# A change to a kernel

A Trainium2 kernel in raw Bass. Each change is traced through the code before it is run; then its result is given, and at the end why.

## The inputs

From the reference program:

~~~python
kernel_name = 'mk_adj_preln_d1_adj_r2_12b02e'
~~~

The reference program's inputs, by name, type and shape:

~~~text
x: float32 [8, 1024, 256]
adj: float32 [8, 1024, 1024]
L0_gnn_W1: float32 [512, 256]
L0_gnn_b1: float32 [512]
L0_gnn_gamma: float32 [512]
L0_gnn_beta: float32 [512]
L0_gnn_W2: float32 [256, 512]
L0_gnn_b2: float32 [256]
~~~

## The kernel

This version passes the check below. Parts that the changes do not touch are left out, as marked.

~~~python
from contextlib import ExitStack
import concourse.bass as bass
from concourse import mybir
ALU = mybir.AluOpType
ACT = mybir.ActivationFunctionType
RMAX = bass.bass_isa.ReduceOp.max
F32 = mybir.dt.float32
F16 = mybir.dt.float16
BF16 = mybir.dt.bfloat16
U32 = mybir.dt.uint32
P = 128
BANK = 512
HI, LO = 0, 1
H0_SCALE = 2.0 ** 8
PT_SCALE = 2.0 ** -7
W_SCALE = 2.0 ** 8
ZN_SCALE = 2.0 ** 4
XW_SCALE = 2.0 ** -7
BIAS_ROOM = 2.0 ** -8
TINY = 2.0 ** -100
LEAST = 2.0 ** -126
EXPONENT = 0x7F800000
EPS = 1e-5
class Batch:
    def __init__(self, loop, offset):
        self.loop, self.offset, self.slot = loop, offset, offset % 2
    def next(self, k):
        return Batch(self.loop, self.offset + k)
    def index(self):
        return self.loop + self.offset
    def count(self, per_batch, more):
        return self.loop * per_batch + (self.offset * per_batch + more)
def wait_reuse(eng, sem, value):
    if not (isinstance(value, int) and value <= 0):
        eng.wait_ge(sem, value)
def hypergraph_block(nc, x, adj, first_weights, w1t, b1, gamma, beta, w2t, b2, out):
    N, C, DIN = x.shape
    DH = w1t.shape[1]
    DOUT = w2t.shape[1]
    T = C // P
    DT = DIN // P
    HT_ = DH // P
    assert C == 1024 and T == 8 and DIN == DOUT == 256 and DH == BANK and N % 2 == 0 and N >= 4
    ONE = DIN
    LO_AT = DIN + 8
    HL = LO_AT + DIN
    GROUPS = 4
    GT = T // GROUPS
    QUARTERS = 4
    QT = T // QUARTERS
    X_STEPS, Z_STEPS, N_STEPS = 11, 11, 5
    EARLY_DEGREES = (3, 5)
    Z_BEHIND = 2
    ZRING = 6
    RING = 8
    BIAS_BANK, DEGREE_BANK = 7, 6
    WPARTS = 3
    CT_FIRST = 6
    PER_BATCH = 5 * T + 4
    with ExitStack() as ctx:
        def sb(name, shape, dt=F32):
            return ctx.enter_context(nc.sbuf_tensor(name, shape, dt))
        def sem(name):
            return ctx.enter_context(nc.semaphore(name))
        adj_in = sb("adj_in", [P, T, C])
        inc = sb("incidence", [P, 2, T, C], BF16)
        inc_t = sb("incidence_t", [P, 2, T, T, P], BF16)
        x_in = sb("x_in", [P, T, DIN])
        u = sb("h0_ring", [P, 2, GT, DIN])
        h0 = sb("h0_split", [P, T, HL], F16)
        res = sb("residual", [P, 2, T, DOUT])
        edge = sb("edge_means", [P, T, 2, DIN], F16)
        pt = sb("pt_split", [P, DT, 2, C], F16)
        z = sb("z", [P, T, DH])
        zt = z[:, :, :].bitcast(F16).rearrange("p t (k c) -> p t k c", c=P)
        zs = sb("z_split_ring", [P, ZRING, 2, DH], F16)
        xw = sb("xw_split", [P, T, 2, DOUT], F16)
        xf = sb("xw_ring", [P, 2, DOUT])
        w1s = sb("w1_split", [P, DT, 2, DH], F16)
        w2s = sb("w2_split", [P, HT_, 2, DOUT], F16)
        b1_row = sb("b1_row", [P, DH])
        b2_row = sb("b2_row", [P, DOUT])
        bw_row = sb("bias_w2_row", [P, DOUT])
        edge_w = sb("edge_weights", [P, C])
        junk = sb("junk", [P, C])
# ... lines 86 to 93 left out
        be = sb("edge_inverse", [P, 2, T])
        gb = sb("gamma_beta", [P, 2, HT_])
        w_col = sb("first_weight_columns", [P, WPARTS, T])
        w_part = sb("first_weight_parts", [P, T, WPARTS], BF16)
# ... lines 98 to 102 left out
        spare = xw[:, :, :, :].rearrange("p t s o -> p (t s o)").bitcast(F32)
        w2f = spare[:, 0:HT_ * DOUT].rearrange("p (h o) -> p h o", o=DOUT)
        gf = spare[:, HT_ * DOUT:2 * HT_ * DOUT].rearrange("p (h o) -> p h o", o=DOUT)
        beta_cols = zs[:, 0:2, :, :].rearrange("p r s h -> p (r s h)").bitcast(F32)[:, 0:HT_ * P].rearrange("p (t m) -> p t m", m=P)
        acc_ring = ctx.enter_context(nc.psum_tensor("acc", [P, RING, BANK], F32))
        def place(stage, b, i):
            first = isinstance(b.loop, int) and b.offset == 0
            opening = isinstance(b.loop, int) and b.offset < 2
            last = isinstance(b.loop, int) and b.offset == N - 1
            k = b.offset
            if stage == "A":
                at = (0, 2 * T + 4)[k] if opening else 8 * T + PER_BATCH * (k - 2)
            elif stage == "B":
                at = T if first else 4 * T + 4 + PER_BATCH * (k - 1)
            elif stage == "C":
                at = T + 4 if first else 6 * T + PER_BATCH * (k - 1)
            elif stage == "D":
                at = 3 * T + 4 + PER_BATCH * k - (T if last else 0)
            elif stage == "E":
                at = 5 * T + PER_BATCH * k - (T + 4 if last else 0)
            else:
                at = 7 * T + PER_BATCH * k - (2 * T + 4 if last else 0)
            return (at + i) % RING
        def bank(stage, b, i):
            return acc_ring[:, place(stage, b, i), :]
        def u_tile(b, t):
            return res[:, b.slot, t, :] if b.offset < 2 else u[:, t // GT % 2, t % GT, :]
        def u_group(b, g):
            return res[:, b.slot, GT * g:GT * (g + 1), :] if b.offset < 2 else u[:, g % 2, :, :]
        def counts(b, half):
            at = place("A", b, T // 2 * half)
            return acc_ring[:, at:at + T // 2, ONE]
        x_loaded = sem("x_loaded")
        w_loaded = sem("w_loaded")
        adj_loaded = [sem(f"adj_loaded{q}") for q in range(QUARTERS)]
        x_first = sem("x_first")
        weights_loaded = sem("weights_loaded")
        w1_loaded = sem("w1_loaded")
        rows_loaded = sem("rows_loaded")
        stored = [sem(f"stored{q}") for q in range(QUARTERS)]
        ones_set = sem("ones_set")
        max_here = sem("max_here")
        max_all = sem("max_all")
        bias_step = sem("bias_step")
        w1_scale = sem("w1_scale")
        w2_scale = sem("w2_scale")
        x_half = sem("x_half")
        z_half = sem("z_half")
        col_loaded = sem("col_loaded")
        col_step = sem("col_step")
        first_degree = sem("first_degree")
        deg_read = sem("deg_read")
        b2_loaded = sem("b2_loaded")
        res_base = sem("res_base")
        w2_loaded = sem("w2_loaded")
        beta_ready = sem("beta_ready")
        gamma_w2 = sem("gamma_w2")
        bias_done = sem("bias_done")
        bias_read = sem("bias_read")
        w_hi = sem("w_hi")
        w_ready = sem("w_ready")
# ... lines 164 to 198 left out
        def rows(ap, b):
            if isinstance(b.loop, int):
                part = ap[b.offset:b.offset + 1]
            else:
                part = ap[bass.ds(b.index(), 1)]
            return part.rearrange("b (p t) d -> p (b t) d", t=T)
        block = ctx.enter_context(nc.Block())
        @block.sync
        def _(sp):
            def load_x(b):
                if 1 <= b.offset <= 2:
                    sp.wait_ge(x_added, b.count(T, 0))
                else:
                    wait_reuse(sp, res_ready, b.count(T, 0))
                sp.dma_start(x_in[:, :, :], rows(x, b)).then_inc(x_loaded, 16)
            def load_adj(b, q):
                wait_reuse(sp, inc_ready, b.count(T, QT * (q + 1) - T))
                sp.dma_start(adj_in[:, QT * q:QT * (q + 1), :],
                             rows(adj, b)[:, QT * q:QT * (q + 1), :]).then_inc(adj_loaded[q], 16)
            def load_edge_weights(b):
                if b.offset > 1:
                    sp.wait_ge(deg_done, b.count(T, 0))
                if isinstance(b.loop, int):
                    first = adj[b.offset:b.offset + 1, 0, :]
                else:
                    first = adj[bass.ds(b.index(), 1), 0, :]
                sp.dma_start(edge_w[:, :], first.to_broadcast([P, C])).then_inc(w_loaded, 16)
            def transpose_inc(b, q):
                ts = slice(QT * q, QT * (q + 1))
                sp.dma_start_transpose(inc_t[:, b.slot, ts, :, :].rearrange("p a k c -> p (a k) c"),
                                       inc[:, b.slot, ts, :].rearrange("p a e -> p (a e)"))\
                    .then_inc(inc_t_ready[q], 16)
            def transpose_z(b, q):
                slot = QT * q % ZRING
                sp.dma_start_transpose(zt[:, QT * q:QT * (q + 1), :, :].rearrange("p a k c -> p (a k) c"),
                                       zs[:, slot:slot + QT, :, :].rearrange("p a b h -> p (a b h)"))\
                    .then_inc(zt_ready[q], 16)
            def store(b, q):
                ts = slice(QT * q, QT * (q + 1))
                sp.dma_start(rows(out, b)[:, ts, :], res[:, b.slot, ts, :]).then_inc(stored[q], 16)
            def step(b, load=True, turn_h=True, turn_z=True):
                if turn_h:
                    load_edge_weights(b.next(2))
                for q in range(QUARTERS):
                    if turn_z:
                        sp.wait_ge(zs_ready, b.count(T, T + QT * (q + 1)))
                    if turn_h and q == QUARTERS - 1:
                        sp.wait_ge(inc_ready, b.count(QUARTERS, 3 * QUARTERS) * QT)
                    if turn_z and not turn_h:
                        transpose_z(b.next(1), q)
                        continue
                    sp.wait_ge(out_ready, b.count(QUARTERS, q + 1) * QT)
                    store(b, q)
                    if turn_z:
                        transpose_z(b.next(1), q)
                if turn_z and not turn_h:
                    for q in range(QUARTERS):
                        sp.wait_ge(out_ready, b.count(QUARTERS, q + 1) * QT)
                        store(b, q)
                if turn_h:
                    for q in range(QUARTERS):
                        transpose_inc(b.next(2), q)
                if load:
                    load_x(b.next(3))
                    for q in range(QUARTERS):
                        load_adj(b.next(3), q)
            b0, nxt = Batch(0, 0), Batch(0, 1)
            x_rows = rows(x, b0)
            sp.dma_start(x_in[:, 0:T // 2, :], x_rows[:, 0:T // 2, :]).then_inc(x_first, 16)
            sp.dma_start(x_in[:, T // 2:T, :], x_rows[:, T // 2:T, :]).then_inc(x_loaded, 16)
            for q in range(QUARTERS):
                load_adj(b0, q)
            sp.dma_start(gb[:, 1, :], beta).then_inc(weights_loaded, 16)
            sp.dma_start(gb[:, 0, :], gamma).then_inc(weights_loaded, 16)
            sp.dma_start(w_col[:, 0, :], first_weights).then_inc(col_loaded, 16)
            sp.dma_start(w1f, w1t.rearrange("(t p) h -> p t h", p=P)).then_inc(w1_loaded, 16)
            sp.dma_start(w2f, w2t.rearrange("(t p) o -> p t o", p=P)).then_inc(w2_loaded, 16)
            sp.dma_start(b2_row[:, :], b2.to_broadcast([P, DOUT])).then_inc(b2_loaded, 16)
            for q in range(2):
                sp.wait_ge(inc_ready, QT * (q + 1))
                transpose_inc(b0, q)
            load_x(nxt)
            for q in range(2, QUARTERS):
                sp.wait_ge(inc_ready, QT * (q + 1))
                transpose_inc(b0, q)
            for q in range(QUARTERS):
                load_adj(nxt, q)
            sp.dma_start(b1_row[:, :], b1.to_broadcast([P, DH])).then_inc(rows_loaded, 16)
            load_edge_weights(nxt)
            for q in range(QUARTERS - 1):
                sp.wait_ge(inc_ready, T + QT * (q + 1))
                transpose_inc(nxt, q)
            sp.wait_ge(inc_ready, 2 * T)
            transpose_inc(nxt, QUARTERS - 1)
            for q in range(QUARTERS):
                sp.wait_ge(zs_ready, QT * (q + 1))
                transpose_z(b0, q)
            load_x(Batch(0, 2))
            for q in range(QUARTERS):
                load_adj(Batch(0, 2), q)
            for n in range(N - 3):
                step(Batch(0, n))
            step(Batch(0, N - 3), load=False)
            step(Batch(0, N - 2), load=False, turn_h=False)
            step(Batch(0, N - 1), load=False, turn_h=False, turn_z=False)
            for q in range(QUARTERS):
                sp.wait_ge(stored[q], 16 * N)
        @block.gpsimd
        def _(pool):
            nc.gpsimd.memset(h0[:, :, ONE:ONE + 1], 1.0).then_inc(ones_set, 1)
            def add_h0(b):
                for t in range(T):
                    pool.wait_ge(u_ready, b.count(T, t + 1))
                    nc.gpsimd.tensor_tensor(x_in[:, t, :], x_in[:, t, :], u_tile(b, t), ALU.add).then_inc(x_added, 1)
                pool.wait_ge(x_added, b.count(T, T))
            def add_b2(b):
                for t in range(T):
                    if t % QT == 0:
                        wait_reuse(pool, stored[t // QT], b.count(16, -16))
                    nc.gpsimd.tensor_tensor(res[:, b.slot, t, :], x_in[:, t, :], b2_row[:, :],
                                            ALU.add).then_inc(res_ready, 1)
            pool.wait_ge(weights_loaded, 32)
            for ht in range(HT_):
                last = nc.gpsimd.tensor_copy(beta_cols[:, ht, :], gb[:, 1, ht:ht + 1].to_broadcast([P, P]))
            last.then_inc(beta_ready, 1)
            pool.wait_ge(max_here, 1)
            nc.gpsimd.partition_all_reduce(wall[:, 0:2], wm[:, 0:2], P, RMAX).then_inc(max_all, 1)
            pool.wait_ge(w_hi, 1)
            pool.wait_ge(x_step, 2 * X_STEPS)
            nc.gpsimd.tensor_tensor(w1s[:, :, LO, :], w1f, w1s[:, :, HI, :], ALU.subtract).then_inc(w_ready, 1)
            pool.wait_ge(c_drained, T // 2)
            for t in range(T):
                nc.gpsimd.tensor_tensor(res[:, 1, t, :], x_in[:, t, :], res[:, 1, t, :], ALU.add).then_inc(x_added, 1)
            pool.wait_ge(w_hi, 2)
            nc.gpsimd.tensor_tensor(w2s[:, :, LO, :], gf, w2s[:, :, HI, :], ALU.subtract).then_inc(w_ready, 1)
            pool.wait_ge(x_added, 2 * T)
            add_h0(Batch(0, 2))
            pool.wait_ge(b2_loaded, 16)
            for slot in range(2):
                for t in range(T):
                    nc.gpsimd.tensor_tensor(res[:, slot, t, :], res[:, slot, t, :], b2_row[:, :],
                                            ALU.add).then_inc(res_ready, 1)
            add_b2(Batch(0, 2))
            for n in range(1, N - 2):
                add_h0(Batch(0, n + 2))
                add_b2(Batch(0, n + 2))
        @block.tensor
        def _(pe):
            def first_stage_a():
                b = Batch(0, 0)
                order = [(ct, et) for ct in range(CT_FIRST) for et in range(T)]
                order += [(ct, et) for et in range(T) for ct in range(CT_FIRST, T)]
                pe.wait_ge(ones_set, 1)
                for ct, et in order:
                    if et == 0:
                        pe.wait_ge(inc_ready, ct + 1)
                        pe.wait_ge(h0_ready, ct // GT + 1)
                    acc = bank("A", b, et)
                    cols = slice(P * et, P * (et + 1))
                    nc.tensor.matmul(acc[:, 0:ONE + 1], inc[:, b.slot, ct, cols], h0[:, ct, 0:ONE + 1],
                                     start=(ct == 0), stop=False)
                    last = nc.tensor.matmul(acc[:, 0:DIN], inc[:, b.slot, ct, cols], h0[:, ct, LO_AT:HL],
                                            start=False, stop=(ct == T - 1))
                    if ct == T - 1:
                        last.then_inc(a_done, 1)
            def bias_times_w2():
                pe.wait_ge(beta_ready, 1)
                pe.wait_ge(w2_loaded, 16)
                for ht in range(HT_):
                    last = nc.tensor.matmul(acc_ring[:, BIAS_BANK, 0:DOUT], beta_cols[:, ht, :], w2f[:, ht, :],
                                            start=(ht == 0), stop=(ht == HT_ - 1))
                last.then_inc(bias_done, 1)
            def first_degrees():
                pe.wait_ge(col_step, 5)
                for ct in range(T):
                    for et in range(T):
                        last = nc.tensor.matmul(acc_ring[:, DEGREE_BANK, WPARTS * ct:WPARTS * (ct + 1)],
                                                inc_t[:, 0, ct, et, :], w_part[:, et, :],
                                                start=(et == 0), stop=(et == T - 1))
                last.then_inc(first_degree, 1)
            def first_stage_b():
                b = Batch(0, 0)
                for half in range(2):
                    if half == 1:
                        bias_times_w2()
                    for q in (2 * half, 2 * half + 1):
                        pe.wait_ge(inc_t_ready[q], 16)
                    if half == 1:
                        first_degrees()
                    for et in range(T):
                        if half == 0:
                            pe.wait_ge(t1_ready, max(et + 1, 2))
                        for dt in range(DT):
                            acc = bank("B", b, 2 * half + dt)
                            for part in (HI, LO):
                                last = nc.tensor.matmul(acc[:, :], edge[:, et, part, P * dt:P * (dt + 1)],
                                                        inc_t[:, b.slot, 4 * half:4 * (half + 1), et, :],
                                                        start=(et == 0 and part == HI), stop=(et == T - 1 and part == LO))
                            if et == T - 1:
                                last.then_inc(b_done, 1)
            def stage_a(b):
                opening = isinstance(b.loop, int) and b.offset < 2
                pe.wait_ge(inc_ready, b.count(T, T))
                pe.wait_ge(h0_ready, b.count(GROUPS, GROUPS))
                for et in range(T):
                    if opening:
                        pe.wait_ge(c_drained, et + 1)
                    else:
# ... lines 407 to 409 left out
                    for ct in range(T):
                        nc.tensor.matmul(acc[:, 0:ONE + 1], inc[:, b.slot, ct, cols], h0[:, ct, 0:ONE + 1],
                                         start=(ct == 0), stop=False)
                        last = nc.tensor.matmul(acc[:, 0:DIN], inc[:, b.slot, ct, cols], h0[:, ct, LO_AT:HL],
                                                start=False, stop=(ct == T - 1))
                    last.then_inc(a_done, 1)
            def stage_b(b):
                for j in range(4):
                    dt, half = j % 2, j // 2
                    if dt == 0:
                        for q in (2 * half, 2 * half + 1):
                            pe.wait_ge(inc_t_ready[q], b.count(16, 16))
                    if not (isinstance(b.loop, int) and b.offset == 0):
                        pe.wait_ge(xf_ready, b.next(-1).count(T, j + 1))
                    acc = bank("B", b, j)
                    for et in range(T):
                        if j == 0:
                            pe.wait_ge(t1_ready, b.count(T, et + 1))
                        for part in (HI, LO):
                            last = nc.tensor.matmul(acc[:, :], edge[:, et, part, P * dt:P * (dt + 1)],
                                                    inc_t[:, b.slot, 4 * half:4 * (half + 1), et, :],
                                                    start=(et == 0 and part == HI), stop=(et == T - 1 and part == LO))
                    last.then_inc(b_done, 1)
            def stage_c(b):
                if isinstance(b.loop, int) and b.offset == 0:
                    pe.wait_ge(w_ready, 1)
                for t in range(T):
                    pe.wait_ge(pt_ready, b.count(4, 2 * (t // 4 + 1)))
                    if isinstance(b.loop, int) and b.offset == 0 and place("C", b, t) == DEGREE_BANK:
                        pe.wait_ge(deg_read, 1)
                    if isinstance(b.loop, int) and b.offset == 0 and place("C", b, t) == BIAS_BANK:
                        pe.wait_ge(bias_read, 1)
                    if not (isinstance(b.loop, int) and b.offset == 0):
                        pe.wait_ge(t2_ready, b.next(-1).count(T, t + 1))
                    acc = bank("C", b, t)
                    k = 0
                    for dt in range(DT):
                        for left, right in ((HI, HI), (HI, LO), (LO, HI)):
                            last = nc.tensor.matmul(acc[:, :], pt[:, dt, left, P * t:P * (t + 1)],
                                                    w1s[:, dt, right, :], start=(k == 0), stop=(k == 3 * DT - 1))
                            k += 1
                    last.then_inc(c_done, 1)
            def stage_d(b):
                final = isinstance(b.loop, int) and b.offset == N - 1
                if isinstance(b.loop, int) and b.offset == 0:
                    pe.wait_ge(w_ready, 2)
                for t in range(T):
                    if final:
                        pe.wait_ge(out_ready, b.next(-1).count(T, t + 1))
                    else:
                        pe.wait_ge(t1_ready, b.next(1).count(T, t + 1))
                    acc = bank("D", b, t)
                    if t % QT == 0:
                        pe.wait_ge(zt_ready[t // QT], b.count(16, 16))
                    k = 0
                    for ht in range(HT_):
                        for left, right in ((HI, HI), (HI, LO), (LO, HI)):
                            last = nc.tensor.matmul(acc[:, 0:DOUT], zt[:, t, HT_ * left + ht, :],
                                                    w2s[:, ht, right, :], start=(k == 0), stop=(k == 3 * HT_ - 1))
                            k += 1
                    last.then_inc(d_done, 1)
            def stage_e(b):
                final = isinstance(b.loop, int) and b.offset == N - 1
                for et in range(T):
                    if final:
# ... lines 475 to 480 left out
                    for ct in range(T):
                        if et == 0:
                            pe.wait_ge(xw_ready, b.count(T, ct + 1))
                        for part in (HI, LO):
                            last = nc.tensor.matmul(acc[:, 0:DOUT], inc[:, b.slot, ct, P * et:P * (et + 1)],
                                                    xw[:, ct, part, :],
                                                    start=(ct == 0 and part == HI), stop=(ct == T - 1 and part == LO))
                    last.then_inc(e_done, 1)
            def stage_f(b):
                final = isinstance(b.loop, int) and b.offset == N - 1
                for ct in range(T):
                    if final:
                        pe.wait_ge(t2_ready, b.count(T, ct + 1))
                    else:
                        pe.wait_ge(c_drained, b.next(1).count(T, ct + 1))
                    acc = bank("F", b, ct)
                    for et in range(T):
                        if ct == 0:
                            pe.wait_ge(t2_ready, b.count(T, et + 1))
                        for part in (HI, LO):
                            last = nc.tensor.matmul(acc[:, 0:DOUT], inc_t[:, b.slot, ct, et, :],
                                                    edge[:, et, part, :],
                                                    start=(et == 0 and part == HI), stop=(et == T - 1 and part == LO))
                    last.then_inc(f_done, 1)
            first_stage_a()
            first_stage_b()
            stage_c(Batch(0, 0))
            stage_a(Batch(0, 1))
            for n in range(N - 2):
                stage_d(Batch(0, n))
                stage_b(Batch(0, n + 1))
                stage_e(Batch(0, n))
                stage_c(Batch(0, n + 1))
                stage_f(Batch(0, n))
                stage_a(Batch(0, n + 2))
            stage_d(Batch(0, N - 2))
            stage_b(Batch(0, N - 1))
            stage_e(Batch(0, N - 2))
            stage_c(Batch(0, N - 1))
            stage_f(Batch(0, N - 2))
            stage_d(Batch(0, N - 1))
            stage_e(Batch(0, N - 1))
            stage_f(Batch(0, N - 1))
        @block.scalar
        def _(act):
            def copy(o, i, **kw):
                return nc.scalar.activation(o, i, ACT.Copy, **kw)
            def root_x(b):
                act.wait_ge(x_step, b.count(X_STEPS, 4))
                nc.scalar.activation(x_ln[:, 1, :], x_ln[:, 0, :], ACT.Sqrt).then_inc(x_step, 1)
            def h0_tiles(b, g):
                if g == 0:
                    act.wait_ge(x_step, b.count(X_STEPS, X_STEPS))
                relu_tiles(b, g)
            def relu_tiles(b, g):
                if b.offset > 1:
                    act.wait_ge(x_added, b.count(T, GT * (g - 1)))
                    act.wait_ge(h0_ready, b.count(GROUPS, g - 1))
                for i in range(GT):
                    t = GT * g + i
                    nc.scalar.activation(u_tile(b, t), x_in[:, t, :], ACT.Relu, scale=x_ln[:, 4, t:t + 1],
                                         bias=x_ln[:, 6, t:t + 1]).then_inc(u_ready, 1)
            def h0_hi_part(b, g):
                act.wait_ge(u_ready, b.count(T, GT * (g + 1)))
                if g == 0:
                    wait_reuse(act, a_done, b.count(T, 0))
                copy(h0[:, GT * g:GT * (g + 1), 0:DIN], u_group(b, g), scale=H0_SCALE).then_inc(h0_hi, 1)
            def z_split(b, t):
                if t == 0 and b.offset == 0:
                    act.wait_ge(z_half, Z_STEPS)
                elif t == (T // 2 if b.offset == 0 else 0):
# ... lines 552 to 560 left out
            def drain_b(b, j):
                act.wait_ge(b_done, b.count(4, j + 1))
                if j == 0:
                    wait_reuse(act, c_done, b.count(T, 0))
                dt, half = j % 2, j // 2
                copy(pt[:, dt, HI, BANK * half:BANK * (half + 1)], bank("B", b, j), scale=PT_SCALE).then_inc(pt_hi, 1)
            def phase_b(b, bx):
                drain_b(b, 0)
# ... lines 569 to 583 left out
            def z_relu_tile(b, t):
                act.wait_ge(c_drained, b.count(T, t + 1))
                nc.scalar.activation(z[:, t, :], z[:, t, :], ACT.Relu).then_inc(z_relu, 1)
            def root_z(b):
                act.wait_ge(z_step, b.count(Z_STEPS, 4))
                nc.scalar.activation(z_ln[:, 1, :], z_ln[:, 0, :], ACT.Sqrt).then_inc(z_step, 1)
            def phase_c(b):
                for t in range(T):
                    z_relu_tile(b, t)
                root_z(b)
                for t in range(T):
                    z_split(b, t)
            def phase_d(b):
                for t in range(T):
                    act.wait_ge(xf_ready, b.count(T, t + 1))
                    copy(xw[:, t, HI, :], xf[:, t % 2, :]).then_inc(xw_hi, 1)
            def phase_e(b):
                if isinstance(b.loop, int) and b.offset == N - 1:
                    act.wait_ge(f_done, b.count(T, 0))
                else:
                    act.wait_ge(b_done, b.count(4, 8))
                for et in range(T):
                    act.wait_ge(e_done, b.count(T, et + 1))
                    copy(edge[:, et, HI, :], bank("E", b, et)[:, 0:DOUT], scale=be[:, b.slot, et:et + 1]).then_inc(t2_hi, 1)
            def t1_hi_part(b, et):
                act.wait_ge(be_step, b.count(4, 2 * (et // (T // 2)) + 2))
                copy(edge[:, et, HI, :], bank("A", b, et)[:, 0:DIN], scale=be[:, b.slot, et:et + 1]).then_inc(t1_hi, 1)
            def phase_a(b):
                act.wait_ge(f_done, b.count(T, -T))
                for et in range(T):
                    t1_hi_part(b, et)
            b0, b1_ = Batch(0, 0), Batch(0, 1)
            act.wait_ge(ones_set, 1)
            nc.scalar.activation(wm[:, 3:4], h0[:, 0, ONE:ONE + 1], ACT.Sqrt)
            act.wait_ge(x_half, 4)
            nc.scalar.activation(x_ln[:, 1, 0:T // 2], x_ln[:, 0, 0:T // 2], ACT.Sqrt).then_inc(x_half, 1)
            act.wait_ge(x_half, X_STEPS)
            for g in range(GROUPS // 2):
                relu_tiles(b0, g)
                h0_hi_part(b0, g)
            act.wait_ge(x_step, 4)
            nc.scalar.activation(x_ln[:, 1, T // 2:T], x_ln[:, 0, T // 2:T], ACT.Sqrt).then_inc(x_step, 1)
            act.wait_ge(x_step, X_STEPS)
            for g in range(GROUPS // 2, GROUPS):
                relu_tiles(b0, g)
                h0_hi_part(b0, g)
            act.wait_ge(weights_loaded, 32)
            act.wait_ge(w2_loaded, 16)
            for ht in range(HT_):
                last = copy(gf[:, ht, :], w2f[:, ht, :], scale=gb[:, 0, ht:ht + 1])
            last.then_inc(gamma_w2, 1)
            for et in range(T):
                t1_hi_part(b0, et)
            act.wait_ge(w1_scale, 5)
            copy(w1s[:, :, HI, :], w1f, scale=wr[:, 2:3])
            copy(w1f, w1f, scale=wr[:, 2:3]).then_inc(w_hi, 1)
            root_x(b1_)
            drain_b(b0, 0)
            drain_b(b0, 1)
            for g in range(GROUPS):
                h0_tiles(b1_, g)
                h0_hi_part(b1_, g)
            drain_b(b0, 2)
            drain_b(b0, 3)
            z_relu_tile(b0, 0)
            act.wait_ge(w2_scale, 5)
            copy(w2s[:, :, HI, :], gf, scale=wr[:, 3:4])
            z_relu_tile(b0, 1)
            copy(gf, gf, scale=wr[:, 3:4]).then_inc(w_hi, 1)
            for t in range(2, T // 2 + 1):
# ... lines 654 to 687 left out
        def _(dve):
            V = nc.vector
# ... lines 690 to 703 left out
            def inverse_root(ln, step_sem, b, steps, scale, ts=slice(0, T)):
                s, root, y, tmp, rstd = (ln[:, i, ts] for i in range(5))
                dve.wait_ge(step_sem, b.count(steps, 5))
                V.reciprocal(y, root).then_inc(step_sem, 1)
                dve.wait_ge(step_sem, b.count(steps, 6))
                V.tensor_tensor(tmp, y, y, ALU.mult).then_inc(step_sem, 1)
                dve.wait_ge(step_sem, b.count(steps, 7))
                V.tensor_tensor(tmp, tmp, s, ALU.mult).then_inc(step_sem, 1)
                dve.wait_ge(step_sem, b.count(steps, 8))
                V.tensor_scalar(tmp, tmp, -0.5 * scale, 1.5 * scale, ALU.mult, ALU.add).then_inc(step_sem, 1)
                dve.wait_ge(step_sem, b.count(steps, 9))
                V.tensor_tensor(rstd, tmp, y, ALU.mult).then_inc(step_sem, 1)
                dve.wait_ge(step_sem, b.count(steps, 10))
                V.scalar_tensor_tensor(out=ln[:, 6, ts], in0=ln[:, 5, ts], scalar=-1.0, in1=rstd, op0=ALU.mult,
                                       op1=ALU.mult).then_inc(step_sem, 1)
            def x_stats(b):
                dve.wait_ge(x_loaded, b.count(16, 16))
                for t in range(T):
                    V.bn_stats(stat[:, t, :], x_in[:, t, :]).then_inc(x_stat, 1)
                variance(x_ln, x_stat, x_step, b, X_STEPS, DIN)
            def h0_lo(b, g):
                dve.wait_ge(h0_hi, b.count(GROUPS, g + 1))
                ts = slice(GT * g, GT * (g + 1))
                V.scalar_tensor_tensor(out=h0[:, ts, LO_AT:HL], in0=u_group(b, g), scalar=H0_SCALE,
                                       in1=h0[:, ts, 0:DIN], op0=ALU.mult, op1=ALU.subtract).then_inc(h0_ready, 1)
            def incidence(b, q):
                dve.wait_ge(adj_loaded[q], b.count(16, 16))
                if q == 0:
                    wait_reuse(dve, e_done, b.count(T, -T))
                for ct in range(QT * q, QT * (q + 1)):
                    V.tensor_scalar(inc[:, b.slot, ct, :], adj_in[:, ct, :], 0.0, None,
                                    ALU.not_equal).then_inc(inc_ready, 1)
            def degree(b, ct):
                if ct == 0:
                    dve.wait_ge(w_loaded, b.count(16, 0))
                    dve.wait_ge(inc_ready, b.count(T, T))
                wait_reuse(dve, deg_done, b.count(T, ct))
                V.scalar_tensor_tensor(out=junk[:, :], in0=inc[:, b.slot, ct, :], scalar=1.0, in1=edge_w[:, :],
                                       op0=ALU.mult, op1=ALU.mult,
                                       accum_out=deg[:, ct:ct + 1]).then_inc(deg_done, 1)
# ... lines 744 to 757 left out
            def second_degree_factor(b):
                V.tensor_scalar(dn2[:, b.slot, :], dn_tmp[:, 2, :], wr[:, 5:6], None, ALU.mult).then_inc(dn_step, 1)
            def b_lo(b, j):
                dve.wait_ge(pt_hi, b.count(4, j + 1))
                dt, half = j % 2, j // 2
                cols = slice(BANK * half, BANK * (half + 1))
                V.scalar_tensor_tensor(out=pt[:, dt, LO, cols], in0=bank("B", b, j), scalar=PT_SCALE,
                                       in1=pt[:, dt, HI, cols], op0=ALU.mult, op1=ALU.subtract).then_inc(pt_ready, 1)
# ... lines 766 to 786 left out
            def drain_c(b, t):
                dve.wait_ge(c_done, b.count(T, t + 1))
                V.scalar_tensor_tensor(out=z[:, t, :], in0=bank("C", b, t)[:, :], scalar=dn1[:, b.slot, t:t + 1],
                                       in1=b1_row[:, :], op0=ALU.mult, op1=ALU.add).then_inc(c_drained, 1)
            def z_stats(b, t):
                dve.wait_ge(z_relu, b.count(T, t + 1))
                V.bn_stats(stat[:, t, :], z[:, t, :]).then_inc(z_stat, 1)
            def phase_c(b):
                for t in range(T + 1):
                    if t < T:
                        if t == 0:
                            dve.wait_ge(dn_step, b.count(N_STEPS, N_STEPS))
                            wait_reuse(dve, d_done, b.count(T, 0))
                        drain_c(b, t)
                    if t >= 1:
                        z_stats(b, t - 1)
                variance(z_ln, z_stat, z_step, b, Z_STEPS, DH)
            def z_lo(b, t):
                dve.wait_ge(zs_hi, b.count(T, t + 1))
                V.tensor_tensor(zs[:, t % ZRING, LO, :], z[:, t, :], zs[:, t % ZRING, HI, :],
                                ALU.subtract).then_inc(zs_ready, 1)
            def phase_d(b, bd=None):
                def add_bias(t):
                    dve.wait_ge(d_done, b.count(T, t + 1))
                    if t >= 2:
                        dve.wait_ge(xw_ready, b.count(T, t - 1))
                    V.scalar_tensor_tensor(out=xf[:, t % 2, :], in0=bank("D", b, t)[:, 0:DOUT], scalar=XW_SCALE,
                                           in1=bw_row[:, :], op0=ALU.mult, op1=ALU.add).then_inc(xf_ready, 1)
                def xw_lo(t):
                    dve.wait_ge(xw_hi, b.count(T, t + 1))
                    V.tensor_tensor(xw[:, t, LO, :], xf[:, t % 2, :], xw[:, t, HI, :],
                                    ALU.subtract).then_inc(xw_ready, 1)
                for t in range(T):
                    add_bias(t)
                    if t >= 1:
                        xw_lo(t - 1)
                    if bd is not None and t in EARLY_DEGREES:
                        degree(bd, EARLY_DEGREES.index(t))
                xw_lo(T - 1)
            def phase_e(b, bd):
                for et in range(T):
                    dve.wait_ge(t2_hi, b.count(T, et + 1))
                    V.scalar_tensor_tensor(out=edge[:, et, LO, :], in0=bank("E", b, et)[:, 0:DOUT],
                                           scalar=be[:, b.slot, et:et + 1], in1=edge[:, et, HI, :],
                                           op0=ALU.mult, op1=ALU.subtract).then_inc(t2_ready, 1)
                    ct = et + len(EARLY_DEGREES)
                    if bd is not None and ct < T:
                        degree(bd, ct)
                    if bd is not None and ct == T:
                        node_inverse(bd)
            def phase_f(b, bi, bz):
                if bz is not None:
                    inverse_root(z_ln, z_step, bz, Z_STEPS, ZN_SCALE)
                for ct in range(T):
                    if bi is not None and ct < QUARTERS:
                        incidence(bi, ct)
                    dve.wait_ge(f_done, b.count(T, ct + 1))
                    dve.wait_ge(res_ready, b.count(T, ct + 1))
                    if ct == 0:
                        dve.wait_ge(dn_step, b.count(N_STEPS, N_STEPS))
                    V.scalar_tensor_tensor(out=res[:, b.slot, ct, :], in0=bank("F", b, ct)[:, 0:DOUT],
                                           scalar=dn2[:, b.slot, ct:ct + 1], in1=res[:, b.slot, ct, :],
                                           op0=ALU.mult, op1=ALU.add).then_inc(out_ready, 1)
                    if bz is not None and ct >= Z_BEHIND:
                        z_lo(bz, ct - Z_BEHIND)
            def edge_inverse(b, half):
                hs = slice(T // 2 * half, T // 2 * (half + 1))
                dve.wait_ge(a_done, b.count(T, T // 2 * (half + 1)))
                V.tensor_scalar(be_cnt[:, hs], counts(b, half), 1.0, None, ALU.max).then_inc(be_step, 1)
                dve.wait_ge(be_step, b.count(4, 2 * half + 1))
                V.reciprocal(be[:, b.slot, hs], be_cnt[:, hs]).then_inc(be_step, 1)
            def t1_lo_part(b, et):
                dve.wait_ge(t1_hi, b.count(T, et + 1))
                V.scalar_tensor_tensor(out=edge[:, et, LO, :], in0=bank("A", b, et)[:, 0:DIN],
                                       scalar=be[:, b.slot, et:et + 1], in1=edge[:, et, HI, :],
                                       op0=ALU.mult, op1=ALU.subtract).then_inc(t1_ready, 1)
            def phase_a(b, bz):
                for et in range(T):
                    if et % (T // 2) == 0:
                        edge_inverse(b, et // (T // 2))
                    if et < Z_BEHIND:
                        z_lo(bz, T - Z_BEHIND + et)
                    t1_lo_part(b, et)
            def split_weights():
                dve.wait_ge(col_loaded, 16)
                V.tensor_copy(w_part[:, :, 0], w_col[:, 0, :]).then_inc(col_step, 1)
                for k in range(1, WPARTS):
                    dve.wait_ge(col_step, 2 * k - 1)
                    V.tensor_tensor(w_col[:, k, :], w_col[:, k - 1, :], w_part[:, :, k - 1],
                                    ALU.subtract).then_inc(col_step, 1)
                    dve.wait_ge(col_step, 2 * k)
                    V.tensor_copy(w_part[:, :, k], w_col[:, k, :]).then_inc(col_step, 1)
            def largest(i, src):
                return V.tensor_reduce(wm[:, i:i + 1], src, mybir.AxisListType.XY, ALU.max,
                                       apply_absolute_value=True)
            def factor(i, step_sem, power):
                dve.wait_ge(max_all, 1)
                V.tensor_scalar(wall[:, i:i + 1], wall[:, i:i + 1], TINY, None, ALU.max).then_inc(step_sem, 1)
                dve.wait_ge(step_sem, 1)
                V.tensor_scalar(wp[:, i:i + 1].bitcast(U32), wall[:, i:i + 1].bitcast(U32), EXPONENT, None,
                                ALU.bitwise_and).then_inc(step_sem, 1)
                dve.wait_ge(step_sem, 2)
                V.reciprocal(wr[:, i:i + 1], wp[:, i:i + 1]).then_inc(step_sem, 1)
                V.tensor_scalar(wr[:, 4 + i:5 + i], wp[:, i:i + 1], power, None, ALU.mult).then_inc(step_sem, 1)
                dve.wait_ge(step_sem, 4)
                V.tensor_scalar(wr[:, 2 + i:3 + i], wr[:, i:i + 1], W_SCALE, None, ALU.mult).then_inc(step_sem, 1)
            b0, nxt = Batch(0, 0), Batch(0, 1)
            lower, upper = slice(0, T // 2), slice(T // 2, T)
            dve.wait_ge(x_first, 16)
            for t in range(T // 2):
                V.bn_stats(stat[:, t, :], x_in[:, t, :]).then_inc(x_stat, 1)
            variance(x_ln, x_stat, x_half, b0, X_STEPS, DIN, lower)
            dve.wait_ge(x_loaded, 16)
            for t in range(T // 2, T):
                V.bn_stats(stat[:, t, :], x_in[:, t, :]).then_inc(x_stat, 1)
                if t == T // 2 + 1:
                    inverse_root(x_ln, x_half, b0, X_STEPS, 1.0, lower)
            incidence(b0, 0)
            h0_lo(b0, 0)
            variance(x_ln, x_stat, x_step, b0, X_STEPS, DIN, upper)
            h0_lo(b0, 1)
            inverse_root(x_ln, x_step, b0, X_STEPS, 1.0, upper)
            incidence(b0, 1)
            h0_lo(b0, 2)
            incidence(b0, 2)
            h0_lo(b0, 3)
            incidence(b0, 3)
            for g in range(GROUPS):
                ts = slice(GT * g, GT * (g + 1))
                V.tensor_tensor(res[:, 0, ts, :], x_in[:, ts, :], res[:, 0, ts, :], ALU.add).then_inc(x_added, GT)
            split_weights()
            dve.wait_ge(w1_loaded, 16)
            largest(0, w1f)
            dve.wait_ge(gamma_w2, 1)
            largest(1, gf).then_inc(max_here, 1)
            for half in range(2):
                edge_inverse(b0, half)
                for et in range(T // 2 * half, T // 2 * (half + 1)):
                    t1_lo_part(b0, et)
            factor(0, w1_scale, 1.0 / (H0_SCALE * PT_SCALE * W_SCALE))
            x_stats(nxt)
            inverse_root(x_ln, x_step, nxt, X_STEPS, 1.0)
            b_lo(b0, 0)
            b_lo(b0, 1)
            dve.wait_ge(bias_done, 1)
            largest(2, acc_ring[:, BIAS_BANK:BIAS_BANK + 1, 0:DOUT]).then_inc(bias_step, 1)
            V.tensor_copy(bw_row[:, :], acc_ring[:, BIAS_BANK, 0:DOUT]).then_inc(bias_read, 1)
            dve.wait_ge(bias_step, 1)
            V.scalar_tensor_tensor(out=wall[:, 1:2], in0=wm[:, 2:3], scalar=BIAS_ROOM, in1=wall[:, 1:2],
                                   op0=ALU.mult, op1=ALU.max).then_inc(bias_step, 1)
            dve.wait_ge(bias_step, 2)
            factor(1, w2_scale, 1.0 / (ZN_SCALE * W_SCALE * XW_SCALE))
            incidence(nxt, 0)
            h0_lo(nxt, 0)
            dve.wait_ge(first_degree, 1)
            V.tensor_reduce(deg[:, :], acc_ring[:, DEGREE_BANK, 0:WPARTS * T].rearrange("p (t k) -> p t k", k=WPARTS),
                            mybir.AxisListType.X, ALU.add).then_inc(deg_done, T)
            dve.wait_ge(deg_done, T)
            dve.sem_inc(deg_read, 1)
            node_inverse(b0)
            h0_lo(nxt, 1)
            incidence(nxt, 1)
            h0_lo(nxt, 2)
            b_lo(b0, 2)
            b_lo(b0, 3)
            dve.wait_ge(rows_loaded, 16)
            dve.wait_ge(dn_step, N_STEPS - 1)
            drain_c(b0, 0)
            incidence(nxt, 2)
            drain_c(b0, 1)
# ... lines 957 to 983 left out
            dve.wait_ge(w2_scale, 5)
            dve.wait_ge(bias_read, 1)
            V.tensor_scalar(bw_row[:, :], bw_row[:, :], wr[:, 1:2], ZN_SCALE * W_SCALE * XW_SCALE,
                            ALU.mult, ALU.mult).then_inc(bias_step, 1)
            second_degree_factor(b0)
            z_lo(b0, 4)
# ... lines 990 to 1015 left out
def kernel(x, adj, L0_gnn_W1, L0_gnn_b1, L0_gnn_gamma, L0_gnn_beta, L0_gnn_W2, L0_gnn_b2):
# ... lines 1017 to 1019 left out
    arrays = {
# ... lines 1021 to 1025 left out
        "gamma": np.ascontiguousarray(np.transpose(np.reshape(L0_gnn_gamma, (-1, P)))),
        "beta": np.ascontiguousarray(np.transpose(np.reshape(L0_gnn_beta, (-1, P)))),
        "w2t": np.ascontiguousarray(np.transpose(L0_gnn_W2)),
        "b2": np.ascontiguousarray(np.reshape(L0_gnn_b2, (1, -1))),
    }
    nc = bacc.Bacc("TRN2", target_bir_lowering=False, num_devices=1)
    ins = [nc.dram_tensor(name, a.shape, mybir.dt.from_np(a.dtype), kind="ExternalInput").ap()
           for name, a in arrays.items()]
    out = nc.dram_tensor("out", arrays["x"].shape, F32, kind="ExternalOutput").ap()
# ... lines 1035 to 1037 left out
~~~

## The check

Each version is built for the chip and then run in the instruction-level simulator with its race detector on. The run must end, and the outputs must be finite and agree with the reference within bounds. A version can fail by a data race, a semaphore race, a deadlock, NaN or inf, wrong values, a read of memory that it has not written, or a refusal by the build. The simulator fills memory that was never written with NaN and refuses most reads of bytes that still belong to an earlier tile.

## Change 1, to the kernel above

~~~diff
--- before.py
+++ after.py
@@ -53,7 +53,8 @@
     Z_BEHIND = 2
     ZRING = 6
     RING = 8
-    BIAS_BANK, DEGREE_BANK = 7, 6
+    DEGREE_BANK = 6
+    BIAS_AT = LO_AT
     WPARTS = 3
     CT_FIRST = 6
     PER_BATCH = 5 * T + 4
@@ -129,6 +130,7 @@
             return res[:, b.slot, t, :] if b.offset < 2 else u[:, t // GT % 2, t % GT, :]
         def u_group(b, g):
             return res[:, b.slot, GT * g:GT * (g + 1), :] if b.offset < 2 else u[:, g % 2, :, :]
+        bias_sums = acc_ring[:, 6:8, BIAS_AT:BIAS_AT + P]
         def counts(b, half):
             at = place("A", b, T // 2 * half)
             return acc_ring[:, at:at + T // 2, ONE]
@@ -137,6 +139,7 @@
         adj_loaded = [sem(f"adj_loaded{q}") for q in range(QUARTERS)]
         x_first = sem("x_first")
         weights_loaded = sem("weights_loaded")
+        beta_loaded = sem("beta_loaded")
         w1_loaded = sem("w1_loaded")
         rows_loaded = sem("rows_loaded")
         stored = [sem(f"stored{q}") for q in range(QUARTERS)]
@@ -266,13 +269,13 @@
             x_rows = rows(x, b0)
             sp.dma_start(x_in[:, 0:T // 2, :], x_rows[:, 0:T // 2, :]).then_inc(x_first, 16)
             sp.dma_start(x_in[:, T // 2:T, :], x_rows[:, T // 2:T, :]).then_inc(x_loaded, 16)
+            sp.dma_start(w2f, w2t.rearrange("(t p) o -> p t o", p=P)).then_inc(w2_loaded, 16)
+            sp.dma_start(gb[:, 1, :], beta).then_inc(beta_loaded, 16)
             for q in range(QUARTERS):
                 load_adj(b0, q)
-            sp.dma_start(gb[:, 1, :], beta).then_inc(weights_loaded, 16)
             sp.dma_start(gb[:, 0, :], gamma).then_inc(weights_loaded, 16)
             sp.dma_start(w_col[:, 0, :], first_weights).then_inc(col_loaded, 16)
             sp.dma_start(w1f, w1t.rearrange("(t p) h -> p t h", p=P)).then_inc(w1_loaded, 16)
-            sp.dma_start(w2f, w2t.rearrange("(t p) o -> p t o", p=P)).then_inc(w2_loaded, 16)
             sp.dma_start(b2_row[:, :], b2.to_broadcast([P, DOUT])).then_inc(b2_loaded, 16)
             for q in range(2):
                 sp.wait_ge(inc_ready, QT * (q + 1))
@@ -317,7 +320,7 @@
                         wait_reuse(pool, stored[t // QT], b.count(16, -16))
                     nc.gpsimd.tensor_tensor(res[:, b.slot, t, :], x_in[:, t, :], b2_row[:, :],
                                             ALU.add).then_inc(res_ready, 1)
-            pool.wait_ge(weights_loaded, 32)
+            pool.wait_ge(beta_loaded, 16)
             for ht in range(HT_):
                 last = nc.gpsimd.tensor_copy(beta_cols[:, ht, :], gb[:, 1, ht:ht + 1].to_broadcast([P, P]))
             last.then_inc(beta_ready, 1)
@@ -364,9 +367,10 @@
             def bias_times_w2():
                 pe.wait_ge(beta_ready, 1)
                 pe.wait_ge(w2_loaded, 16)
-                for ht in range(HT_):
-                    last = nc.tensor.matmul(acc_ring[:, BIAS_BANK, 0:DOUT], beta_cols[:, ht, :], w2f[:, ht, :],
-                                            start=(ht == 0), stop=(ht == HT_ - 1))
+                for half in range(2):
+                    for ht in range(HT_):
+                        last = nc.tensor.matmul(bias_sums[:, half, :], beta_cols[:, ht, :],
+                                                w2f[:, ht, P * half:P * (half + 1)], start=(ht == 0), stop=(ht == HT_ - 1))
                 last.then_inc(bias_done, 1)
             def first_degrees():
                 pe.wait_ge(col_step, 5)
@@ -379,8 +383,6 @@
             def first_stage_b():
                 b = Batch(0, 0)
                 for half in range(2):
-                    if half == 1:
-                        bias_times_w2()
                     for q in (2 * half, 2 * half + 1):
                         pe.wait_ge(inc_t_ready[q], 16)
                     if half == 1:
@@ -437,7 +439,6 @@
                     pe.wait_ge(pt_ready, b.count(4, 2 * (t // 4 + 1)))
                     if isinstance(b.loop, int) and b.offset == 0 and place("C", b, t) == DEGREE_BANK:
                         pe.wait_ge(deg_read, 1)
-                    if isinstance(b.loop, int) and b.offset == 0 and place("C", b, t) == BIAS_BANK:
                         pe.wait_ge(bias_read, 1)
                     if not (isinstance(b.loop, int) and b.offset == 0):
                         pe.wait_ge(t2_ready, b.next(-1).count(T, t + 1))
@@ -502,6 +503,7 @@
                                                     edge[:, et, part, :],
                                                     start=(et == 0 and part == HI), stop=(et == T - 1 and part == LO))
                     last.then_inc(f_done, 1)
+            bias_times_w2()
             first_stage_a()
             first_stage_b()
             stage_c(Batch(0, 0))
@@ -627,7 +629,7 @@
             for g in range(GROUPS // 2, GROUPS):
                 relu_tiles(b0, g)
                 h0_hi_part(b0, g)
-            act.wait_ge(weights_loaded, 32)
+            act.wait_ge(weights_loaded, 16)
             act.wait_ge(w2_loaded, 16)
             for ht in range(HT_):
                 last = copy(gf[:, ht, :], w2f[:, ht, :], scale=gb[:, 0, ht:ht + 1])
@@ -914,7 +916,6 @@
             for g in range(GROUPS):
                 ts = slice(GT * g, GT * (g + 1))
                 V.tensor_tensor(res[:, 0, ts, :], x_in[:, ts, :], res[:, 0, ts, :], ALU.add).then_inc(x_added, GT)
-            split_weights()
             dve.wait_ge(w1_loaded, 16)
             largest(0, w1f)
             dve.wait_ge(gamma_w2, 1)
@@ -924,13 +925,14 @@
                 for et in range(T // 2 * half, T // 2 * (half + 1)):
                     t1_lo_part(b0, et)
             factor(0, w1_scale, 1.0 / (H0_SCALE * PT_SCALE * W_SCALE))
+            split_weights()
             x_stats(nxt)
             inverse_root(x_ln, x_step, nxt, X_STEPS, 1.0)
             b_lo(b0, 0)
             b_lo(b0, 1)
             dve.wait_ge(bias_done, 1)
-            largest(2, acc_ring[:, BIAS_BANK:BIAS_BANK + 1, 0:DOUT]).then_inc(bias_step, 1)
-            V.tensor_copy(bw_row[:, :], acc_ring[:, BIAS_BANK, 0:DOUT]).then_inc(bias_read, 1)
+            largest(2, bias_sums).then_inc(bias_step, 1)
+            V.tensor_copy(bw_row[:, :].rearrange("p (a o) -> p a o", o=P), bias_sums).then_inc(bias_read, 1)
             dve.wait_ge(bias_step, 1)
             V.scalar_tensor_tensor(out=wall[:, 1:2], in0=wm[:, 2:3], scalar=BIAS_ROOM, in1=wall[:, 1:2],
                                    op0=ALU.mult, op1=ALU.max).then_inc(bias_step, 1)
~~~

### Trace

**Step 1. Hunks in order.**
- H1: `BIAS_BANK` is removed; `BIAS_AT = LO_AT` appears among the constants.
- H2: new view `bias_sums = acc_ring[:, 6:8, BIAS_AT:BIAS_AT + P]`, PSUM banks 6 and 7.
- H3: new semaphore `beta_loaded`.
- H4: the `w2f` and beta loads move ahead of the `load_adj(b0, q)` calls; beta increments `beta_loaded`, and `weights_loaded` keeps only gamma.
- H5: Pool waits for `beta_loaded` ≥ 16.
- H6: `bias_times_w2` becomes two groups of four matmuls into `bias_sums[:, half, :]`.
- H7: its call leaves `first_stage_b`.
- H8: in `stage_c`, the `bias_read` wait joins the `DEGREE_BANK` branch.
- H9: `bias_times_w2()` becomes the first PE work.
- H10: ACT waits for `weights_loaded` ≥ 16.
- H11, H12: `split_weights()` moves after `factor(0, ...)`; `largest(2, ...)` and the `bw_row` copy read `bias_sums`.

**Step 2. Names and shapes (H1, H2, H6, H12).** `LO_AT = DIN + 8` = 264 is defined above `BIAS_AT`. The columns are 264..391 of 512, bytes 1056..1567 of a 2 KiB bank, fp32 aligned. Half 0 goes to bank 6 from `w2f[:, ht, 0:128]`, half 1 to bank 7 from columns 128..255. Each output is [128, 128] fp32 inside one bank. The copy reads [128, 2, 128] with partitions in dim 0 and a later step of one bank, 512 elements inside the tensor's row of 4096. The destination `bw_row` viewed as `p a o` has the same shape and order. `largest` reduces over XY, and the operand still has two free dims. Each DVE instruction has one PSUM input. The printed uses of `BIAS_BANK` were three (the matmul, `stage_c`, the DVE reads), and all are edited.

**Step 3. Load semaphores (H3, H4, H5, H10).** `weights_loaded` now has one increment of 16 and one printed wait at 16. `beta_loaded` has one DMA and one wait. `w2_loaded` still has one DMA, awaited by PE and ACT at 16. With one DMA each, 16 means that transfer has landed. `w2f` aliases `xw`, first written in `phase_d` behind `xf_ready` and `d_done`, far later. Can PE's new first waits block forever? `beta_ready` needs only the beta DMA and four Pool copies, and SP issues both loads with no wait in front. No cycle forms here.

**Step 4. Do stage A's groups spoil the bias sums?** `place("A", b0, et)` gives `at = 0`, so `et` = 6 and 7 land on banks 6 and 7. Their writes are `acc[:, 0:ONE + 1]` (columns 0..256) and `acc[:, 0:DIN]`. These miss 264..391. Each bank's first write has `start=(ct == 0)`. The Trainium skill, "PSUM — Partial Sum Buffer", states that such a start clears the written-bits over the whole bank but leaves the data readable, and that matmuls start and complete in program order. The bias groups are issued before stage A, so they are complete before those bits are cleared, and nothing accumulates onto them afterwards. DVE and ACT reads of banks 6 and 7 in stage A follow `a_done`, which comes after the bias matmuls.

**Step 5. Other PE writes to banks 6 and 7 before the bias read.** Stage B of b0 has `at = T`, so j = 0..3 use banks 0..3. Stage C of b0 has `at = 12`: t = 0 is bank 4, t = 2 bank 6, t = 3 bank 7, t = 7 bank 3. At t = 2 PE waits for `deg_read` and `bias_read`; t = 3 is issued after those waits. `largest(2, ...)` increments `bias_step`, not `bias_read`. DVE waits for `bias_step` ≥ 1 before reaching `dve.sem_inc(deg_read, 1)`, so that read has finished as well. The full-bank writes of stage C are therefore ordered.

**Step 6. `first_degrees` against the bias reads.** One writer remains. `first_degrees` writes `acc_ring[:, DEGREE_BANK, WPARTS * ct:WPARTS * (ct + 1)]`: bank 6, columns 0..2 for ct = 0, 12..14 for ct = 4, 21..23 for ct = 7, on all 128 partitions, 64 matmuls. DVE's `largest(2, bias_sums)` and the `bw_row` copy now read bank 6, columns 264..391. Before the change they read bank 7 only. Is either side ordered after the other?

PE's waits before `first_degrees`: `t1_ready` up to 8 in half 0, `inc_t_ready[2]` and `[3]` ≥ 16, and `col_step` ≥ 5. On DVE, the eighth `t1_ready` and the fifth `col_step` increments come from `t1_lo_part` and `split_weights()`, both issued before `x_stats(nxt)` and so before the bias reads. The transposes depend on `inc_ready` ≤ 8, earlier still. No wait on `bias_read` or `bias_step` precedes these matmuls.

DVE's waits before the bias reads: `pt_hi` ≥ 2 in `b_lo(b0, 1)`, which follows `b_done` ≥ 2, the last increment of half 0, issued on PE before `first_degrees`. Then `bias_done` ≥ 1, now met at the start of the kernel. `x_loaded` ≥ 32 depends on `x_added` ≥ 8, and the `x_step` waits on `root_x`. `dve.wait_ge(first_degree, 1)` stands later, after `h0_lo(nxt, 0)`. `variance` is partly left out, and nothing is assumed of it.

Neither direction has an edge. The same page states that two engines on one bank and quadrant collide even at disjoint columns, and that PSUM must be guarded by bank, not by address. A PE write of bank 6 and two DVE reads of bank 6 are unordered: a bank conflict.

**Step 7. Could it be closed through ACT?** `drain_b(b0, 0)` and `drain_b(b0, 1)` wait for `b_done` 1 and 2; the `c_done` reuse wait has value 0 and is skipped. `drain_b(b0, 2)`, which would imply `first_degrees` is complete, comes after, and DVE's `b_lo(b0, 2)` stands after the bias reads. The gap stays open. In timing, half 0 and `first_degrees` run on PE while DVE does eight `bn_stats` and the root chain, so the matmuls may finish earlier in a given schedule; no semaphore guarantees it.

**Step 8. The moved `split_weights()` (H11, H12).** It waits for `col_loaded` and its own `col_step` 1..4, ending at 5. PE waits for 5 only at half 1, after it has produced every `a_done` that DVE needs earlier. `factor(0, ...)` needs `max_all` from Pool, which needs `max_here`, issued before. No cycle appears. The move does add an edge: `first_degrees` now follows all `t1_lo_part` reads of bank 6. `w_part` is written before its first read, by way of `col_step`.

**Step 9. Removed waits (H7).** The `beta_ready` and `w2_loaded` waits moved with the call to the front of PE's stream, so they still precede everything. `beta_cols` aliases `zs`, written only after stage C, well after `bias_done`.

**Step 10. Weighing.** The values are computed correctly, the semaphores count cleanly, and no deadlock or illegal operand was found in the printed lines. The one fault is the missing order between `first_degrees` and the DVE reads of `bias_sums` on bank 6, and it is absent on every schedule. The bytes are disjoint, so a detector that compared addresses only would let the run pass; the check counts bank conflicts among its races. The forecast is a data race on PSUM bank 6, raised around stage B of batch 0.

Verdict before the run: it fails with a data race (chance of passing: 24 in 100).

### Result

The version failed with a data race.

~~~text
PsumBankConflict: PSUM bank conflict (core 0): DVE READ(acc) and the earlier PE WRITE(acc) both use PSUM bank 6, partitions 0-31, and nothing orders them: the earlier instruction is PE instruction #232 and engine DVE is only synchronized with PE instructions through #168.
Prior Instruction I-807 :  PE Matmult out=[dt.float32@acc_set+3093:[[4096, 128], [1, 3]]] in=[dt.bfloat16@first_weight_parts_set+21:[[24, 128], [1, 3]], dt.bfloat16@incidence_t_set+8064:[[16384, 128], [1, 128]]] start_tensor_calc=False stop_tensor_calc=True tile_size=(128, 128) tile_position=(0, 0)  update:S[first_degree]++1
Current Instruction I-7215 : DVE TensorReduce wait:S[bias_done]>=1 out=[dt.float32@weight_max_set+2:[[4, 128], [1, 1]]] in=[dt.float32@acc_set+3336:[[4096, 128], [512, 2], [1, 128]]] op=AluOpType.max axis=AxisListType.XY apply_absolute_value=True  update:S[bias_step]++1
~~~

## Trying a fix

Step 6 found this fault: the message's earlier PE matmul (#232, `first_degree` update) writes bank 6, while DVE's `largest(2, bias_sums)` reads banks 6 and 7, synchronized with PE only through #168. DVE needs its `first_degree` wait before both bias reads; making PE wait instead would hold `first_stage_b` behind DVE.

~~~diff
--- before.py
+++ after.py
@@ -932,4 +932,5 @@
             b_lo(b0, 1)
             dve.wait_ge(bias_done, 1)
+            dve.wait_ge(first_degree, 1)
             largest(2, bias_sums).then_inc(bias_step, 1)
             V.tensor_copy(bw_row[:, :].rearrange("p (a o) -> p a o", o=P), bias_sums).then_inc(bias_read, 1)
@@ -941,5 +942,4 @@
             incidence(nxt, 0)
             h0_lo(nxt, 0)
-            dve.wait_ge(first_degree, 1)
             V.tensor_reduce(deg[:, :], acc_ring[:, DEGREE_BANK, 0:WPARTS * T].rearrange("p (t k) -> p t k", k=WPARTS),
                             mybir.AxisListType.X, ALU.add).then_inc(deg_done, T)
~~~

The moved wait orders both bias reads and the degree reduction after every matmul of `first_degrees`. Stage C still waits for `deg_read` and `bias_read` before writing bank 6. PE reaches `first_degree` through transposes and `col_step` work that precede the moved wait, so no cycle appears. The remaining risk is a fault hidden until now, such as the reading of sums whose written-bits later starts cleared; their bytes should remain intact. Chance of passing: 87 in 100.

The patched version passed the check.

The run confirms that `dve.wait_ge(first_degree, 1)` ahead of `largest(2, bias_sums)` closes the conflict without a deadlock; the patched version was not run on a chip. The patch cures the fault. It gives up the overlap of DVE's bias reads, `factor(1, ...)`, `incidence(nxt, 0)` and `h0_lo(nxt, 0)` with `first_degrees`. By reading alone, a `bias_read` wait on PE before `first_degrees()` would order the pair too; that version was not run.

## Why change 1 failed

The rule is in the Trainium skill, "PSUM — Partial Sum Buffer": two engines on one bank and quadrant must be ordered even at disjoint columns. Before the change the bias lay in bank 7 alone, so its reads shared no bank with the degrees. That page says an overlap on the chip raises a collision error and can return wrong reads; whether the two overlap in time on a chip was not tested.

The trace in hindsight. Step 6 decided it, and the message bears it out. Step 8 is false in "The move does add an edge": PE's wait for `t1_ready` up to 8 in half 0, listed in step 6, already ordered `first_degrees` after every `t1_lo_part` read of batch 0. The first result settles step 10's doubt, since the detector compares banks, and shows that the left-out lines of `variance` add no later order from PE. The patched version's pass agrees with step 4: stage A's starts did not spoil the bias sums.

To carry over. When a result is packed into spare columns of a PSUM bank, list every access, read or write, that another engine makes to that bank, before and after the result's reads, including one-off groups such as `first_degrees`. Each that shares a quadrant with the reader needs an order with it, direct or through a chain of semaphores, since disjoint columns do not separate two engines in one bank and quadrant.
